# A change to a kernel

A Trainium2 kernel in Tile. Each change is traced through the code before it is run; then its result is given, and at the end why.

## The inputs

From the reference program:

~~~python
kernel_name = 'mk_macaron_d1_jaxref_r8_ac37a9'
_drawn_inputs = setup_inputs
def setup_inputs(seed: int=0):
    np.random.seed(seed)
    _w = jnp.asarray
    def _L0_attn_setup():
        import jax, jax.numpy as jnp
        import numpy as np
        D_MODEL = 128
        NUM_HEADS = 16
        D_K = D_MODEL // NUM_HEADS
        BATCH, SEQ = (2, 256)
        key = jax.random.key(seed)
        k = jax.random.split(key, 5)
        std = np.sqrt(2.0 / (D_MODEL + D_MODEL)).astype(np.float32)
        return {'x': jax.random.normal(k[0], (BATCH, SEQ, D_MODEL), dtype=jnp.float32), 'WQ': jax.random.normal(k[1], (D_MODEL, D_MODEL), dtype=jnp.float32) * std, 'WK': jax.random.normal(k[2], (D_MODEL, D_MODEL), dtype=jnp.float32) * std, 'WV': jax.random.normal(k[3], (D_MODEL, D_MODEL), dtype=jnp.float32) * std, 'WO': jax.random.normal(k[4], (D_MODEL, D_MODEL), dtype=jnp.float32) * std}
    _L0_attn_in = _L0_attn_setup()
    def _L0_ffn_setup():
        import jax, jax.numpy as jnp
        import numpy as np
        B, T, D, H, E, TOPK = (2, 256, 128, 256, 8, 2)
        key = jax.random.key(seed)
        ks = jax.random.split(key, 5)
        s_in = 1.0 / np.sqrt(D)
        s_hid = 1.0 / np.sqrt(H)
        return {'x': jax.random.normal(ks[0], (B, T, D), dtype=jnp.float32), 'gate_w': jax.random.normal(ks[1], (E, D), dtype=jnp.float32) * s_in, 'w1': jax.random.normal(ks[2], (E, H, D), dtype=jnp.float32) * s_in, 'w2': jax.random.normal(ks[3], (E, D, H), dtype=jnp.float32) * s_hid, 'w3': jax.random.normal(ks[4], (E, H, D), dtype=jnp.float32) * s_in}
    _L0_ffn_in = _L0_ffn_setup()
    _d = {'L0_attn_x': _L0_attn_in['x'], 'L0_attn_WQ': _L0_attn_in['WQ'], 'L0_attn_WK': _L0_attn_in['WK'], 'L0_attn_WV': _L0_attn_in['WV'], 'L0_attn_WO': _L0_attn_in['WO'], 'L0_ffn_gate_w': _L0_ffn_in['gate_w'], 'L0_ffn_w1': _L0_ffn_in['w1'], 'L0_ffn_w2': _L0_ffn_in['w2'], 'L0_ffn_w3': _L0_ffn_in['w3']}
    _x0 = _d['L0_attn_x']
    _d['L0_attn_x'] = jax.random.normal(jax.random.fold_in(jax.random.key(seed), 1), (16, 256, 128), dtype=_x0.dtype)
    del _x0
    return _d
def setup_inputs(seed=0):
    import zlib
    import numpy as np
    out = dict(_drawn_inputs(seed))
    spreads = {}
    factors = {}
    for name, (base, spread) in spreads.items():
        noise = np.random.default_rng([zlib.crc32(name.encode()), seed]).standard_normal(out[name].shape)
        drawn = base * np.exp(spread * noise) if base else spread * noise
        out[name] = jnp.asarray(drawn.astype(out[name].dtype))
    for name, factor in factors.items():
        out[name] = (out[name] * factor).astype(out[name].dtype)
    return out
~~~

## The kernel

This version passes the check below. Parts that the changes do not touch are left out, as marked.

~~~python
import itertools
from contextlib import ExitStack
from types import SimpleNamespace
import concourse.bass as bass
import concourse.tile as tile
from concourse import mybir
from concourse.bass import ts
from concourse.masks import make_identity
from concourse._compat import with_exitstack
FP = mybir.dt.float32
BF = mybir.dt.bfloat16
I32 = mybir.dt.int32
AF = mybir.ActivationFunctionType
ALU = mybir.AluOpType
AX = mybir.AxisListType
PSUM = bass.MemoryType.PSUM
P = 128
NB, SEQ, D = 16, 256, 128
NH, DK = 16, 8
NE, NHID = 8, 256
NHC = NHID // P
NG = NH // 4
SET = (0, 0, 0, 1)
FROM = ((0,) * 4, (DK,) * 4, (2 * DK,) * 4, (0, 0, DK, DK))
TOP = (24, 25, 26, 27)
BLK = 512
NBLK = NB * SEQ // BLK
TPB = BLK // P
NT = NB * SEQ // P
EPS = 1e-5
HT = NT // 2
JG = 3
NJG = 13
class InTurn:
    def __init__(self, *pools):
        self.pools = itertools.cycle(pools)
    def tile(self, *args, **kwargs):
        return next(self.pools).tile(*args, **kwargs)
class Part:
    def __init__(self, first, blocks, scratch):
        self.first, self.blocks = first, blocks
        self.ht = blocks * TPB
        self.nj = 2 * self.ht + NE - 1
        self.ng = -(-self.nj // JG)
        self.x, self.y = scratch
MASKED = -1e30
# ... lines 47 to 60 left out
):
    nc = tc.nc
    const = ctx.enter_context(tc.tile_pool(name="const", bufs=1))
    xpool = ctx.enter_context(tc.tile_pool(name="xpool", bufs=1))
    tpool = ctx.enter_context(tc.tile_pool(name="tpool", bufs=2))
    work = ctx.enter_context(tc.tile_pool(name="work", bufs=2))
    small = ctx.enter_context(tc.tile_pool(name="small", bufs=6))
# ... lines 68 to 79 left out
    for t in range(NBLK):
        xs.append(xpool.tile([P, TPB, D], FP, tag=f"x{t}", name=f"x{t}"))
    def load_x(*blocks):
        for t in blocks:
            nc.sync.dma_start(
                out=xs[t], in_=x[ts(t, BLK), :].rearrange("(c p) d -> p c d", p=P)
            )
    def scratch(name, blocks):
        rows = Part(0, blocks, (None, None)).nj * P
        return tuple(tc.dram_tile([rows, D], FP, name=f"{name}_{s}") for s in "xy")
    places = [scratch(f"rows{i}", n) for i, n in enumerate((1, 3, 4))]
    ZW = 16
    zeros = const.tile([P, ZW * D], FP)
    nc.vector.memset(zeros, 0.0)
    def clear(i, queue=nc.sync):
        rows = places[i][0].rearrange("(p c) d -> p (c d)", p=P)
        n = rows.shape[1]
        for at in range(0, n, ZW * D):
            w = min(ZW * D, n - at)
            queue.dma_start(out=rows[:, at : at + w], in_=zeros[:, 0:w])
    gw_sb = const.tile([D, NE], FP)
# ... lines 101 to 104 left out
    w13_sb = const.tile([D, NE, 2, NHID], FP)
    w2_sb = const.tile([P, NHC, NE, D], FP)
    w13_f = w13_sb.rearrange("d e w h -> d (e w h)")
    w2_f = w2_sb.rearrange("p c e d -> p (c e d)")
    for n, w in enumerate((w1, w3)):
        nc.sync.dma_start(out=w13_sb[:, :, n, :], in_=w.rearrange("d (e h) -> d e h", h=NHID))
    nc.sync.dma_start(out=w2_sb, in_=w2)
    clear(1)
    load_x(4, 5, 6, 7)
    wq_in = const.tile([D, NG, 4, 32], FP)
    wk_in = const.tile([D, NG, 4, 32], FP)
    wv_sb = const.tile([D, D], FP)
    wo_sb = const.tile([D, D], FP)
# ... lines 118 to 121 left out
    ident = const.tile([P, P], FP)
    make_identity(nc, ident)
    neg_half = const.tile([P, TPB], FP)
    nc.gpsimd.memset(neg_half, -0.5)
    rank = const.tile([P, HT, NE], FP)
    for e in range(NE):
        nc.gpsimd.memset(rank[:, :, e], float(NE - e))
    ones_b = const.tile([P, P], BF)
    nc.vector.memset(ones_b, 1.0)
    before_f = const.tile([P, P], FP)
    nc.gpsimd.memset(before_f, 1.0)
    nc.gpsimd.affine_select(
        out=before_f,
        in_=before_f,
        compare_op=ALU.is_gt,
        fill=0.0,
        base=0,
        pattern=[[1, P]],
        channel_multiplier=-1,
    )
    before_b = const.tile([P, P], BF)
    nc.vector.tensor_copy(before_b, before_f)
    zero8 = const.tile([P, NE], FP)
    nc.vector.memset(zero8, 0.0)
    scans = []
    for i in range(2):
        sc = const.tile([P, NE + HT, NE], FP, tag=f"scan{i}", name=f"scan{i}")
        nc.vector.memset(sc, 0.0)
        scans.append(sc)
    jgrid_i = const.tile([1, NJG * 4, NE], I32)
    nc.gpsimd.iota(
        jgrid_i, pattern=[[JG, NJG], [1, 4], [0, NE]], base=0, channel_multiplier=0
    )
    jgrid = const.tile([1, NJG * 4, NE], FP)
    nc.vector.tensor_copy(jgrid, jgrid_i)
    logits = const.tile([P, NT, NE], FP)
    placed, mpads, tops, vaugs = [], [], [], []
    def cleared(shape, tag):
        t = const.tile(shape, FP, tag=tag, name=tag)
        names = " ".join("abcd"[: len(shape) - 1])
        nc.scalar.copy(t.rearrange(f"p {names} -> p ({names})"), zeros[:, 0:1024])
        return t
    def value_columns(i):
        vaugs.append(cleared([P, 2, NH, 32], f"vaug{i}"))
    def value_ones(i):
        va = vaugs[i]
        va6 = va.rearrange("p k (j m i) c -> p (k j) m i c", j=2, m=2)
        for m in range(2):
            nc.gpsimd.memset(va6[:, :, m, :, 16 * m + DK], 1.0)
    for i in range(2):
        mpads.append(cleared([P, 2, NG, 4, 32], f"mpad{i}")[:, :, 0 : NG // 2])
        tops.append(const.tile([P, NG, 4, 3], FP, tag=f"top{i}", name=f"top{i}"))
    for i in range(2):
        value_columns(i)
    def moments(t):
        return finished(moments_in_steps(t))
    def finished(steps):
        while True:
            try:
                next(steps)
            except StopIteration as e:
                return e.value
    def moments_in_steps(t):
        xt = xs[t]
        st = small.tile([P, TPB, 6], FP, tag="bnst", name="st")
        mv = small.tile([P, TPB, 2], FP, tag="bnmv", name="mv")
        for c in range(TPB):
            if c == TPB // 2:
                yield
            nc.vector.bn_stats(st[:, c, :], xt[:, c, :])
            nc.vector.bn_aggr(mv[:, c, :], st[:, c, :])
        ve = small.tile([P, TPB], FP, tag="ve", name="ve")
        nc.vector.tensor_scalar(ve, mv[:, :, 1], EPS, None, ALU.add)
        rstd = small.tile([P, TPB], FP, tag="rstd", name="rstd")
        nc.gpsimd.tensor_tensor(rstd, ve, neg_half, ALU.pow)
        return mv, rstd
    def normed_by(t, mv, rstd):
        return finished(normed_in_steps(t, mv, rstd))
    def normed_in_steps(t, mv, rstd):
        xn = xpool.tile([P, TPB, D], FP, tag=f"xn{t}", name=f"xn{t}")
        for c in range(TPB):
            if c == TPB // 2:
                yield
            nc.vector.tensor_scalar(
                xn[:, c, :],
                xs[t][:, c, :],
                mv[:, c, 0:1],
                rstd[:, c : c + 1],
                ALU.subtract,
                ALU.mult,
            )
        return xn
    def normed_by_scalar(t, mv, rstd, shared=False):
        less = small.tile([P, TPB], FP, tag="less", name="less")
        nc.vector.scalar_tensor_tensor(less, mv[:, :, 0], -1.0, rstd, ALU.mult, ALU.mult)
        xn = xpool.tile([P, TPB, D], FP, tag=f"xn{t}", name=f"xn{t}")
        for c in range(TPB):
            if shared and c >= TPB // 2:
                nc.vector.tensor_scalar(
                    xn[:, c, :],
                    xs[t][:, c, :],
                    mv[:, c, 0:1],
                    rstd[:, c : c + 1],
                    ALU.subtract,
                    ALU.mult,
                )
                continue
            nc.scalar.activation(
                xn[:, c, :],
                xs[t][:, c, :],
                AF.Identity,
                scale=rstd[:, c : c + 1],
                bias=less[:, c : c + 1],
            )
        return xn
    def norm_in_steps(t):
        mv, rstd = yield from moments_in_steps(t)
        yield
        return (yield from normed_in_steps(t, mv, rstd))
    def transposed(t, xn, ps, cuts=1):
        pt = ps.tile([P, BLK], FP, tag="misc", name="pt")
        for c in range(TPB):
            nc.tensor.transpose(pt[:, ts(c, P)], xn[:, c, :], ident)
        xnT = tpool.tile([D, BLK], FP, tag=f"xnT{t % 2}", name=f"xnT{t}")
        for h in range(cuts):
            w = BLK // cuts
            nc.scalar.copy(xnT[:, ts(h, w)], pt[:, ts(h, w)])
        return xnT
    untaken = {}
    def gate_logits(t, xnT, ps, late=False):
        pl = ps.tile([P, TPB, NE], FP, tag="misc", name="pl")
        for c in range(TPB):
            nc.tensor.matmul(
                out=pl[:, c, :], lhsT=xnT[:, ts(c, P)], rhs=gw_sb, start=True, stop=True
            )
        untaken[t] = pl
        if not late:
            take_logits(t)
    def take_logits(t):
        nc.vector.tensor_copy(logits[:, ts(t, TPB), :], untaken.pop(t))
    def route(part, ps):
        return finished(route_in_steps(part, ps))
    def route_in_steps(part, ps):
        ht = part.ht
        full = [P, ht, NE]
        lg = logits[:, part.first * TPB : part.first * TPB + ht, :]
        def new(name, shape=full, dt=FP, bufs=2):
            if ht in shape:
                at = shape.index(ht)
                big = work.tile(
                    shape[:at] + [HT] + shape[at + 1 :], dt, tag=f"g_{name}", name=name, bufs=bufs
                )
                return big[tuple([slice(None)] * at + [slice(0, ht)])]
            return work.tile(shape, dt, tag=f"g_{name}", name=name, bufs=bufs)
        def over(v):
            return v.unsqueeze(2).to_broadcast(full)
        def first_max(v, n):
            m = new(f"m{n}", [P, ht])
            nc.vector.tensor_reduce(m, v, AX.X, ALU.max)
            r = new(f"r{n}")
            nc.vector.tensor_tensor(r, v, over(m), ALU.is_equal)
            nc.vector.tensor_tensor(r, r, rank[:, 0:ht, :], ALU.mult)
            rm = new(f"rm{n}", [P, ht])
            nc.vector.tensor_reduce(rm, r, AX.X, ALU.max)
            hot = new(f"hot{n}")
            nc.vector.tensor_tensor(hot, r, over(rm), ALU.is_equal)
            return m, hot
        m1, hot1 = first_max(lg, 1)
        yield
        rest = new("rest")
        nc.vector.scalar_tensor_tensor(rest, hot1, -3.0e38, lg, ALU.mult, ALU.add)
        m2, hot2 = first_max(rest, 2)
        yield
        both = new("both", full, BF)
        nc.vector.tensor_tensor(both, hot1, hot2, ALU.add)
        d = new("d", [P, ht])
        nc.vector.tensor_tensor(d, m2, m1, ALU.subtract)
        ex = new("ex", [P, ht])
        nc.scalar.activation(ex, d, AF.Exp)
        bf = both.rearrange("p t e -> p (t e)")
        yield
        pc = ps.tile([P, ht, NE], FP, tag="misc", name="pc")
        nc.tensor.matmul(
            out=pc.rearrange("p t e -> p (t e)"), lhsT=ones_b, rhs=bf, start=True, stop=True
        )
        pos = ps.tile([P, ht, NE], FP, tag="misc", name="pos")
        nc.tensor.matmul(
            out=pos.rearrange("p t e -> p (t e)"), lhsT=before_b, rhs=bf, start=True, stop=True
        )
        src = scans[0]
        nc.vector.tensor_copy(src[:, NE : NE + ht, :], pc)
        place = new("place")
        nc.vector.tensor_copy(place, pos)
        yield
        for n in range((ht - 1).bit_length()):
            dst = scans[(n + 1) % 2]
            s = 1 << n
            nc.vector.tensor_tensor(
                dst[:, NE : NE + ht, :],
                src[:, NE : NE + ht, :],
                src[:, NE - s : NE - s + ht, :],
                ALU.add,
            )
            src = dst
        yield
        count = src[:, NE + ht - 1, :]
        ci = new("ci", [P, NE], I32)
        nc.vector.tensor_scalar(ci, count, float(P - 1), None, ALU.add)
        nc.vector.tensor_scalar(ci, ci, 7, None, ALU.arith_shift_right)
        nt = new("nt", [P, NE])
        nc.vector.tensor_copy(nt, ci)
        upto = new("upto", [P, NE])
        nc.vector.tensor_tensor_scan(upto, nt, zero8, 0.0, ALU.add, ALU.add)
        base = new("base", [P, NE])
        nc.vector.tensor_tensor(base, upto, nt, ALU.subtract)
        row = new("row")
        nc.vector.scalar_tensor_tensor(
            row,
            base.unsqueeze(1).to_broadcast(full),
            float(P),
            src[:, NE - 1 : NE - 1 + ht, :],
            ALU.mult,
            ALU.add,
        )
        nc.vector.tensor_tensor(row, row, place, ALU.add)
        yield
        rows = new("rows", [P, 2, ht])
        pick = new("pick")
        for n, hot in enumerate((hot1, hot2)):
            nc.vector.tensor_tensor(pick, hot, row, ALU.mult)
            nc.vector.tensor_reduce(rows[:, n, :], pick, AX.X, ALU.add)
        rowi = new("rowi", [P, 2, ht], I32, bufs=3)
        nc.vector.tensor_copy(rowi, rows)
        yield
        grid = [1, part.ng * 4, NE]
        past = work.tile([1, NJG * 4, NE], FP, tag="g_past", name="past")[:, 0 : part.ng * 4, :]
        nc.vector.tensor_tensor(
            past,
            jgrid[:, 0 : part.ng * 4, :],
            upto[0:1, :].unsqueeze(1).to_broadcast(grid),
            ALU.is_ge,
        )
        ej = work.tile([1, NJG * 4], FP, tag="g_ej", name="ej")[:, 0 : part.ng * 4]
        nc.vector.tensor_reduce(ej, past, AX.X, ALU.add)
        eji = work.tile([1, NJG * 4], I32, tag="g_eji", name="eji", bufs=3)
        nc.vector.tensor_scalar(eji[:, 0 : part.ng * 4], ej, float(NE - 1), None, ALU.min)
        den = new("den", [P, ht])
        nc.vector.tensor_scalar(den, ex, 2.0, 2.0, ALU.mult, ALU.add)
        c = new("c", [P, 2, ht], bufs=3)
        nc.vector.reciprocal(c[:, 0, :], den)
        nc.vector.tensor_tensor(c[:, 1, :], ex, c[:, 0, :], ALU.mult)
        return rowi, eji, c
    def scatter(part, xns, rowi):
        key = f"scatter{groups[0]}"
        groups[0] += 1
        for t in range(part.ht):
            for n in range(2):
                i = nc.gpsimd.indirect_dma_start(
                    out=part.x,
                    out_offset=bass.IndirectOffsetOnAxis(ap=rowi[:, n, t : t + 1], axis=0),
                    in_=xns[part.first + t // TPB][:, t % TPB, :],
                    in_offset=None,
                )
                apart(i, key)
                yield
    groups = [0]
    def apart(i, key):
        tc.declare_no_dep(i.ins, group=key, reason="rows of their own")
        tc.add_to_no_dep_group(key, i.ins)
    def experts(part, eji):
        loaded, xTs, gs, es, ws = {}, {}, {}, {}, {}
        ys = {}
        def tiles(g):
            return min(JG, part.nj - g * JG)
        def load(g):
            xg = work.tile([P, JG, D], FP, tag="xg", name="xg", bufs=3)
            n = tiles(g)
            nc.sync.dma_start(
                out=xg[:, 0:n, :],
                in_=part.x[g * JG * P : (g * JG + n) * P, :].rearrange("(c p) d -> p c d", p=P),
            )
            loaded[g] = xg
        def turn(g):
# ... lines 405 to 411 left out
            px = made.banks.x.tile([P, JG, P], FP, tag="x", name="px")
            xg = loaded.pop(g)
            for c in range(tiles(g)):
                nc.tensor.transpose(px[:, c, :], xg[:, c, :], ident)
            xT = work.tile([D, JG, P], FP, tag="xgT", name="xgT", bufs=2)
            nc.scalar.copy(xT[:, 0 : tiles(g), :], px[:, 0 : tiles(g), :])
            xTs[g] = xT
        def weigh(j):
            g, c = divmod(j, JG)
            wt = work.tile([D, 2 * NHC, P], FP, tag="wt", name="wt", bufs=3)
            nc.vector.tensor_copy(
                wt.rearrange("d k h -> d (k h)"),
                w13_f[:, bass.ds(es[g][c] * (2 * NHID), 2 * NHID)],
            )
            ws[j] = wt
        def hidden(j):
            g, c = divmod(j, JG)
            ph = made.banks.h.tile([P, 2, NHC, P], FP, tag="h", name="ph")
            wt = ws.pop(j)
            for k in range(2 * NHC):
                nc.tensor.matmul(
                    out=ph[:, k // NHC, k % NHC, :],
                    lhsT=wt[:, k, :],
                    rhs=xTs[g][:, c, :],
                    start=True,
                    stop=True,
                )
            gt = work.tile([P, NHC, P], FP, tag="gt", name="gt", bufs=4)
            if made.by_tanh:
                nc.scalar.activation(gt, ph[:, 0], AF.Tanh, scale=0.5)
            else:
                nc.scalar.activation(gt, ph[:, 0], AF.Silu)
            gs[j] = gt
            return ph
        def gated(j, ph):
            gt = gs[j]
            if made.by_tanh:
                nc.vector.scalar_tensor_tensor(gt, gt, 1.0, ph[:, 0], ALU.add, ALU.mult)
                nc.vector.scalar_tensor_tensor(gt, gt, 0.5, ph[:, 1], ALU.mult, ALU.mult)
            else:
                nc.vector.tensor_tensor(gt, gt, ph[:, 1], ALU.mult)
        def project(j):
            g, c = divmod(j, JG)
            if c == 0:
                ys[g] = made.banks.y.tile([P, JG, D], FP, tag="y", name="py")
            gt = gs.pop(j)
            for hc in range(NHC):
                nc.tensor.matmul(
                    out=ys[g][:, c, :],
                    lhsT=gt[:, hc, :],
# ... lines 462 to 465 left out
            if c == tiles(g) - 1:
                n = c + 1
                yg = work.tile([P, JG, D], FP, tag="yg", name="yg", bufs=3)
# ... lines 469 to 475 left out
        def fetch():
            load(0)
            load(1)
        def begin(banks):
            made.banks = banks
            turn(0)
            weigh(0)
            weigh(1)
            made.begun = True
        def run():
            for j in range(part.nj + 2):
                made.at = j
                ph = hidden(j) if j < part.nj else None
                if j < part.nj and j % JG == 0:
                    g = j // JG
                    if g + 2 < part.ng:
# ... lines 492 to 503 left out
    def combine(part, rowi, c, after_block):
        late = []
        def add():
            t, n, yt = late.pop(0)
            b, k = divmod(t, TPB)
            xt = xs[part.first + b]
            nc.vector.scalar_tensor_tensor(
                xt[:, k, :], yt, c[:, n, t : t + 1], xt[:, k, :], ALU.mult, ALU.add
            )
            if k == TPB - 1 and n == 1:
                after_block(part.first + b)
        for t in range(part.ht):
            for n in range(2):
                yt = work.tile([P, D], FP, tag="yt", name="yt", bufs=8)
# ... lines 518 to 529 left out
    tick = const.tile([P, 1], FP)
    def every_other(transfers):
        for _ in transfers:
            yield
            yield
    def psum(stack, name, bufs, side=None):
        return stack.enter_context(tc.tile_pool(name=name, bufs=bufs, space=PSUM, side=side))
    def expert_banks(stack, one, hidden, side=None):
        return SimpleNamespace(
            x=psum(stack, "ps_x", one, side),
            h=psum(stack, "ps_h", hidden, side),
            y=psum(stack, "ps_y", one, side),
        )
    def manual():
        return tc.manual_schedule(
            engines={
                mybir.EngineType.PE,
                mybir.EngineType.Pool,
                mybir.EngineType.DVE,
                mybir.EngineType.Activation,
            }
        )
    pools = {}
# ... lines 553 to 556 left out
        side=(0, 0),
# ... lines 558 to 561 left out
        ahead=True,
    ):
        following = None
        def transfer():
            nc.gpsimd.memset(tick, 0.0)
            return next(beside, done)
# ... lines 568 to 603 left out
    def attention(after):
        NP = NH // 2
        normed, ahead, xns, routes = {}, {}, {}, []
        qps, kps, qms = {}, {}, {}
        moves = []
        routing = [False]
        def ready(t):
            ahead[t] = yield from norm_in_steps(t)
            yield
        def project(b):
# ... lines 614 to 617 left out
            qp = qps[b] = work.tile([P, NG, SEQ], FP, tag="qp", name="qp", bufs=3)
            kp = kps[b] = work.tile([P, 2, SEQ], FP, tag="kp", name="kp", bufs=3)
            def columns(i, pp):
                nc.tensor.matmul(out=pp, lhsT=placed[i], rhs=xT, start=True, stop=True)
            def both():
                pp = pools["side"].tile([P, SEQ], FP, tag="misc", name="ppb")
                columns(2, pp)
                nc.scalar.activation(qp[:, NG - 1, :], pp, AF.Copy, scale=q_own[:, NG - 1 : NG])
                for to, of in ((0, P // 2), (P // 2, 0)):
                    to, of = slice(to, to + P // 2), slice(of, of + P // 2)
                    nc.scalar.activation(
                        kp[to, 1, :], pp[of, :], AF.Identity, bias=k_bias[to, 1:2]
                    )
            pp = pools["side"].tile([P, SEQ], FP, tag="misc", name="ppq")
# ... lines 632 to 635 left out
            pp = pools["side"].tile([P, SEQ], FP, tag="misc", name="ppk")
# ... lines 637 to 642 left out
            pv = pools["side"].tile([P, 2, D], FP, tag="misc", name="pv")
# ... lines 644 to 666 left out
        def second_scores(b, p, s):
            j, i0 = p // 2, 2 * (p % 2)
            qm, kp = qms[b], kps[b]
            for to, k, q in ((slice(0, 128), 1, slice(128, 256)), (slice(128, 384), 0, slice(0, 256))):
                for u in range(2):
                    r = slice(32 * (i0 + u), 32 * (i0 + u) + 32)
                    nc.tensor.matmul(
# ... lines 674 to 676 left out
                        start=True,
                        stop=True,
                    )
                yield
        def maxima(b, p, s):
            j, i0 = p // 2, 2 * (p % 2)
            for u in range(2):
                nc.tensor.matmul(
                    out=s[u][:, 128:384], lhsT=ident_b, rhs=mask_qk, start=False, stop=True
                )
            for u in range(2):
# ... lines 688 to 693 left out
        def weights(s):
            pT = work.tile([P, 2, 384], FP, tag="pT", name="pT", bufs=5)
            nc.scalar.activation(pT, s[:, :, 0:384], AF.Exp, scale=DK**-0.5)
            for u in range(2):
                nc.gpsimd.affine_select(
                    out=pT[:, u, 0:256].rearrange("p (n q) -> p n q", q=P),
                    in_=pT[:, u, 0:256].rearrange("p (n q) -> p n q", q=P),
# ... lines 701 to 707 left out
        def scores(b, p):
            s2 = pools["second"].tile([P, 2, 512], FP, tag="w", name="sw") if b >= 0 else None
            s1 = None
            if b + 1 < NB:
                s1 = [pools["first"].tile([P, 512], FP, tag="m", name="sm", bufs=pools["banks"]) for _ in range(2)]
            one = first_scores(b + 1, p ^ 1, s1) if s1 is not None else iter(())
            two = second_scores(b, p, s2) if s2 is not None else iter(())
            for _ in range(2):
                next(one, None)
                next(two, None)
            if s1 is not None:
                maxima(b + 1, p ^ 1, s1)
            return weights(s2) if s2 is not None else None
        def gather_tops(b, jj):
            m, top = mpads[b % 2], tops[b % 2]
            def cols(q):
                return m[:, q, jj, :, TOP[2 * jj] : TOP[2 * jj] + 2].rearrange("p i j -> p j i")
            g = slice(2 * jj, 2 * jj + 2)
            nc.vector.tensor_tensor(cols(1), top[:, g, :, 0], top[:, g, :, 1], ALU.max)
            nc.vector.tensor_copy(cols(0), top[:, g, :, 2])
        def fold(b, jj):
            m = mpads[b % 2]
            if jj == 0:
                qms[b] = work.tile([P, NG, SEQ], FP, tag="qm", name="qm")
            pm = pools["side"].tile([P, SEQ], FP, tag="misc", name="pm")
            for q in range(2):
                nc.tensor.transpose(
                    pm[:, ts(q, P)], m[:, q, jj, :, :].rearrange("p i c -> p (i c)"), ident
                )
            for j in range(2 * jj, 2 * jj + 2):
                nc.vector.scalar_tensor_tensor(
# ... lines 739 to 741 left out
                    qps[b][:, j, :],
                    ALU.mult,
                    ALU.add,
                )
        def values(b, j, pTs, o):
            va = vaugs[b % 3]
            for kt, at, q in ((0, slice(128, 384), slice(0, 256)), (1, slice(0, 128), slice(128, 256))):
                for i in range(4):
                    nc.tensor.matmul(
                        out=o[32 * i : 32 * i + 32, j // 2, q],
                        lhsT=va[:, kt, 4 * j + i, :],
                        rhs=pTs[i // 2][:, i % 2, at],
                        start=(j % 2 == 0 and kt == 0),
                        stop=(j % 2 == 1 and kt == 1),
                    )
        def finish(b, o):
            oT = work.tile([P, 2, SEQ], FP, tag="oT", name="oT")
            nc.scalar.copy(oT, o)
            yield
            pq = pools["side"].tile([P, 2, 2, P], FP, tag="misc", name="pq")
            for q in range(2):
                for jj in range(2):
                    nc.tensor.transpose(pq[:, q, jj, :], oT[:, jj, ts(q, P)], ident)
            heads = pq.rearrange("p q j (i m c) -> p (q j) i m c", i=4, m=2)
            rc = small.tile([P, 4, 4, 2], FP, tag="rc", name="rc")
            nc.vector.reciprocal(rc, heads[:, :, :, :, DK])
            on = work.tile([P, 2, D], FP, tag="on", name="on")
            on6 = on.rearrange("p q (j m i c) -> p (q j) m i c", j=2, m=2, i=4)
            for m in range(2):
                nc.vector.tensor_tensor(
                    on6[:, :, m, :, :],
                    heads[:, :, :, m, 0:DK],
                    rc[:, :, :, m].unsqueeze(3).to_broadcast([P, 4, 4, DK]),
                    ALU.mult,
                )
            yield
            pt = pools["side"].tile([D, SEQ], FP, tag="misc", name="pt_o")
            for q in range(2):
                nc.tensor.transpose(pt[:, ts(q, P)], on[:, q, :], ident)
            onT = work.tile([D, SEQ], FP, tag="onT", name="onT")
            nc.scalar.copy(onT, pt)
            yield
            po = pools["side"].tile([P, 2, D], FP, tag="misc", name="po")
            for q in range(2):
                nc.tensor.matmul(
                    out=po[:, q, :], lhsT=onT[:, ts(q, P)], rhs=wo_sb, start=True, stop=True
                )
            xb = xs[b // 2][:, ts(b % 2, 2), :]
            nc.vector.tensor_tensor(xb, xb, po, ALU.add)
            if b % 2:
                t = b // 2
                yield
                xn = yield from norm_in_steps(t)
                yield
                xnT = transposed(t, xn, pools["side"])
                yield
                gate_logits(t, xnT, pools["side"])
                xns[t] = xn
                h = len(routes)
                part = after[h]
                if t == part.first + part.blocks - 1:
                    routing[0] = True
                    yield
                    routes.append((yield from route_in_steps(part, pools["side"])))
                    routing[0] = False
                    moves[0] = itertools.chain(
                        moves[0], scatter(part, xns, routes[h][0])
                    )
        coming_blocks = [None]
        def opening():
            yield from ready(0)
            for b in range(2):
                yield from project(b)
            coming_blocks[0] = ready(1)
            for _ in range(3):
                next(coming_blocks[0])
                yield
            for p in range(NP):
                scores(-1, p)
                yield
            gather_tops(0, 0)
            yield
            fold(0, 0)
        def steps(transfers, last_batch):
            moves.append(every_other(transfers))
            PROJECT = ((3, 5, 6, 7), (1, 3, 7))
            VALUES = (1, 3)
            BLOCK = ((0,), (3, 6, 7))
            ENDED = ((2, 3, 4, 6, 7), (2, 3, 4))
            OLDER = ((), (0, 4, 5, 6))
            ended, older, last = iter(()), iter(()), None
            coming = iter(())
            for b in range(NB):
                odd = b % 2
                valued, coming = coming, project(b + 2) if b + 2 < NB else iter(())
                if odd and b + 3 < NB:
                    coming_blocks[0] = ready((b + 3) // 2)
                o = None
                pTs = []
                next_tile = None
                for p in range(NP):
                    if b == NB - 1 and p == 0:
                        next_tile = last_batch()
                    pTs.append(scores(b, p))
                    next(moves[0], None)
                    if p == 0:
                        gather_tops(b, 1)
                        if last is not None:
                            values(b - 1, NG - 1, *last)
                            older = itertools.chain(older, ended)
                            ended = finish(b - 1, last[1])
                            next(ended)
                    if p == 1:
                        fold(b, 1)
                    if p == 4 and b + 1 < NB:
                        gather_tops(b + 1, 0)
                    if p == 5 and b + 1 < NB:
                        fold(b + 1, 0)
                    if p in ENDED[odd]:
                        next(ended, None)
                    if p in OLDER[odd] or routing[0] or b == NB - 1:
                        next(older, None)
                    if p in PROJECT[odd]:
# ... lines 865 to 867 left out
                    if p in BLOCK[odd]:
                        next(coming_blocks[0], None)
                    if next_tile is not None:
                        next_tile()
                    if p and p % 2 == 0:
                        if o is None:
                            o = pools["out"].tile([P, 2, SEQ], FP, tag="o", name="o")
# ... lines 875 to 878 left out
            next(ending)
            return itertools.chain(older, ended, ending)
        return opening, steps, routes, moves
    ahead = [Part(0, 1, places[0]), Part(1, 3, places[1]), Part(4, 4, places[2])]
    after = [Part(0, 4, places[2]), Part(4, 3, places[1]), Part(7, 1, places[0])]
    stats, xns, xnTs, routes = {}, {}, {}, []
    def normed(t):
        xns[t] = normed_by_scalar(t, *stats[t])
    with tc.tile_pool(name="ps_first", bufs=8, space=PSUM) as ps:
        def turned(t, cuts=1):
            xnTs[t] = transposed(t, xns[t], ps, cuts)
        def gate(t):
            gate_logits(t, xnTs[t], ps, late=True)
        def some(steps, n):
            for _ in range(n):
                next(steps)
        stats[0] = moments(0)
        m1 = moments_in_steps(1)
        next(m1)
        xns[0] = normed_by_scalar(0, *stats[0], shared=True)
        stats[1] = finished(m1)
        turned(0, 2)
        gate(0)
        stats[2] = moments(2)
        normed(1)
        turned(1)
        gate(1)
        m3 = moments_in_steps(3)
        next(m3)
        normed(2)
        take_logits(0)
        first = route_in_steps(ahead[0], ps)
        some(first, 3)
        stats[3] = finished(m3)
        some(first, 2)
        turned(2)
        gate(2)
        normed(3)
        some(first, 2)
        turned(3)
        gate(3)
        take_logits(1)
        take_logits(2)
        routes.append(finished(first))
        take_logits(3)
        for _ in scatter(ahead[0], xns, routes[0][0]):
            nc.gpsimd.memset(tick, 0.0)
        value_columns(2)
        second_route = route_in_steps(ahead[1], ps)
        some(second_route, 7)
        routes.append(finished(second_route))
        second = scatter(ahead[1], xns, routes[1][0])
        for n in range(6):
            next(second)
            nc.gpsimd.memset(tick, 0.0)
            if n % 2 and n < 4:
                t = ahead[2].first + n // 2
                stats[t] = moments(t)
    beginning.close()
    ident_b = const.tile([P, P], BF)
    mask_f = const.tile([P, P], FP)
    mask_two = const.tile([P, 2, P], BF)
    mask_qk = mask_two.rearrange("p i c -> p (i c)")
    own4 = const.tile([P, 4], FP)
    k_bias = const.tile([P, 2], FP)
    q_own = const.tile([P, NG], FP)
    top_own = const.tile([P, NG], FP)
    def constants():
        nc.vector.tensor_copy(ident_b, ident)
        nc.gpsimd.memset(mask_f, 0.0)
        nc.gpsimd.affine_select(
            out=mask_f,
            in_=mask_f,
# ... lines 952 to 962 left out
        for j in range(NG):
            nc.vector.tensor_reduce(top_own[:, j : j + 1], ident[:, TOP[j] :: 32], AX.X, ALU.add)
        nc.vector.tensor_reduce(k_bias[:, 0:1], top_own[:, 0:3], AX.X, ALU.add, negate=True)
        nc.vector.tensor_reduce(k_bias[:, 1:2], top_own[:, 3:4], AX.X, ALU.add, negate=True)
        yield
        for j in range(NG):
            for i in range(4):
                own = rows4[:, i, FROM[j][i] : FROM[j][i] + DK]
                nc.vector.tensor_reduce(own4[:, i : i + 1], own, AX.X, ALU.add)
            nc.vector.tensor_reduce(q_own[:, j : j + 1], own4, AX.X, ALU.add)
            yield
        for i in range(3):
            value_ones(i)
        w_sb = const.tile([D, 3, 4, 32], FP, tag="w_placed", name="w_placed")
        nc.gpsimd.memset(w_sb, 0.0)
        for n, w_in in enumerate((wq_in, wk_in)):
            for j in range(NG - 1):
                at = FROM[j][0]
                nc.gpsimd.tensor_copy(w_sb[:, n, :, at : at + DK], w_in[:, j, :, 0:DK])
            for h in range(2):
                at, to = FROM[NG - 1][2 * h], 2 * (h ^ n)
                nc.gpsimd.tensor_copy(
                    w_sb[:, 2, to : to + 2, at : at + DK],
                    w_in[:, NG - 1, 2 * h : 2 * h + 2, 0:DK],
                )
            yield
        for n in range(3):
            placed.append(w_sb[:, n].rearrange("d i c -> d (i c)"))
    def others():
        part = ahead[2]
        blocks = range(part.first, part.first + part.blocks)
        for s in range(part.blocks + 2):
            t = part.first + s
            if t in blocks:
                normed(t)
            if t + 2 in blocks:
                stats[t + 2] = moments(t + 2)
            if t - 1 in blocks:
                xnTs[t - 1] = transposed(t - 1, xns[t - 1], pools["side"])
            if t - 2 in blocks:
                gate_logits(t - 2, xnTs[t - 2], pools["side"])
            if s == part.blocks:
                clear(2, nc.scalar)
            yield
        routes.append((yield from route_in_steps(part, pools["side"])))
    def following(moves):
        while True:
            if next(moves[0], 0) is None:
                yield
            elif len(left_routes) == len(after):
                return
            else:
                yield
    def back(part, route, after_block):
        return combine(part, route[0], route[2], after_block)
    def store(t):
        nc.sync.dma_start(
            out=out[ts(t, BLK), :].rearrange("(c p) d -> p c d", p=P), in_=xs[t]
        )
    none = lambda t: None
    opening, steps, left_routes, left_moves = attention(after)
    tiles = experts(ahead[0], routes[0][1])
    tiles = experts_of(
        tiles,
# ... lines 1027 to 1029 left out
        rate=lambda j: 2,
        then=lambda: experts(ahead[1], routes[1][1]),
    )
    tiles = experts_of(
        tiles,
        scatter(ahead[2], xns, routes[2][0]),
        constants(),
        rate=lambda j: 2,
        then=lambda: experts(ahead[2], routes[2][1]),
    )
    experts_of(
        tiles,
        itertools.chain(back(ahead[0], routes[0], none), back(ahead[1], routes[1], none)),
        opening(),
        (2, 1),
        pulls=lambda j: int(j >= 14),
    )
    left, right = ExitStack(), ExitStack()
    pools["second"] = psum(left, "ps_s", 1, "left")
    pools["out"] = psum(left, "ps_o", 1, "left")
    one = psum(left, "ps_m", 1, "left")
    pools["first"], pools["banks"] = psum(right, "ps_f", 1, "right"), 3
    pools["side"] = InTurn(one, psum(right, "ps_m2", 1, "right"))
    opened = ExitStack()
    behind = []
    def last_batch():
        right.close()
        pools["side"] = one
        behind.append(experts(after[0], left_routes[0][1]))
        behind[0].by_tanh = True
        behind[0].fetch()
        behind[0].begin(expert_banks(opened, 1, 2, "right"))
        return lambda: next(behind[0].tiles)
# ... lines 1063 to 1079 left out
        ahead=False,
# ... lines 1081 to 1085 left out
        ahead=False,
# ... lines 1087 to 1089 left out
def kernel(**inputs):
# ... lines 1091 to 1093 left out
    def given(name):
        return np.asarray(inputs[f"L0_{name}"])
    def heads(w):
        padded = np.zeros((D, NH, 32), w.dtype)
        padded[:, :, :DK] = w.reshape(D, NH, DK)
        return padded.reshape(D, NH * 32)
# ... lines 1100 to 1112 left out
    for name, a in laid.items():
        a = np.ascontiguousarray(a)
        arrays[f"in_{name}"] = a
        args.append(
            nc.dram_tensor(f"in_{name}", a.shape, mybir.dt.from_np(a.dtype), kind="ExternalInput").ap()
        )
    args.append(nc.dram_tensor("out_y", (NB * SEQ, D), FP, kind="ExternalOutput").ap())
# ... lines 1120 to 1124 left out
~~~

## The check

Each version is built for the chip and then run in the instruction-level simulator with its race detector on. The run must end, and the outputs must be finite and agree with the reference within bounds. A version can fail by a data race, a semaphore race, a deadlock, NaN or inf, wrong values, a read of memory that it has not written, or a refusal by the build. The simulator fills memory that was never written with NaN and refuses most reads of bytes that still belong to an earlier tile. Tile gives a tile its slot at its first write; tiles of one tag take their slots in the order in which the code first writes them, while other ready work may be reordered; a deadlock over slots is found when the kernel is built.

## Change 1, to the kernel above

~~~diff
--- before.py
+++ after.py
@@ -140,14 +140,16 @@
         channel_multiplier=-1,
     )
     before_b = const.tile([P, P], BF)
-    nc.vector.tensor_copy(before_b, before_f)
+    nc.vector.tensor_scalar(before_b, before_f, -1.0, None, ALU.add)
     zero8 = const.tile([P, NE], FP)
     nc.vector.memset(zero8, 0.0)
-    scans = []
-    for i in range(2):
-        sc = const.tile([P, NE + HT, NE], FP, tag=f"scan{i}", name=f"scan{i}")
-        nc.vector.memset(sc, 0.0)
-        scans.append(sc)
+    goes_on = {}
+    for blocks in (1, 3, 4):
+        n = blocks * TPB
+        go = const.tile([P, NE, n], FP, tag=f"goes_on{n}", name=f"goes_on{n}")
+        nc.gpsimd.memset(go.rearrange("p e t -> p (e t)"), 1.0)
+        nc.gpsimd.memset(go[:, :, 0], 0.0)
+        goes_on[n] = go.rearrange("p e t -> p (e t)")
     jgrid_i = const.tile([1, NJG * 4, NE], I32)
     nc.gpsimd.iota(
         jgrid_i, pattern=[[JG, NJG], [1, 4], [0, NE]], base=0, channel_multiplier=0
@@ -195,20 +197,19 @@
         rstd = small.tile([P, TPB], FP, tag="rstd", name="rstd")
         nc.gpsimd.tensor_tensor(rstd, ve, neg_half, ALU.pow)
         return mv, rstd
-    def normed_by(t, mv, rstd):
-        return finished(normed_in_steps(t, mv, rstd))
     def normed_in_steps(t, mv, rstd):
+        less = small.tile([P, TPB], FP, tag="less", name="less")
+        nc.vector.scalar_tensor_tensor(less, mv[:, :, 0], -1.0, rstd, ALU.mult, ALU.mult)
         xn = xpool.tile([P, TPB, D], FP, tag=f"xn{t}", name=f"xn{t}")
         for c in range(TPB):
             if c == TPB // 2:
                 yield
-            nc.vector.tensor_scalar(
+            nc.scalar.activation(
                 xn[:, c, :],
                 xs[t][:, c, :],
-                mv[:, c, 0:1],
-                rstd[:, c : c + 1],
-                ALU.subtract,
-                ALU.mult,
+                AF.Identity,
+                scale=rstd[:, c : c + 1],
+                bias=less[:, c : c + 1],
             )
         return xn
     def normed_by_scalar(t, mv, rstd, shared=False):
@@ -261,7 +262,7 @@
         nc.vector.tensor_copy(logits[:, ts(t, TPB), :], untaken.pop(t))
     def route(part, ps):
         return finished(route_in_steps(part, ps))
-    def route_in_steps(part, ps):
+    def route_in_steps(part, ps, fine=False, placed_at=None):
         ht = part.ht
         full = [P, ht, NE]
         lg = logits[:, part.first * TPB : part.first * TPB + ht, :]
@@ -280,51 +281,37 @@
             nc.vector.tensor_reduce(m, v, AX.X, ALU.max)
             r = new(f"r{n}")
             nc.vector.tensor_tensor(r, v, over(m), ALU.is_equal)
+            if fine:
+                yield
             nc.vector.tensor_tensor(r, r, rank[:, 0:ht, :], ALU.mult)
             rm = new(f"rm{n}", [P, ht])
             nc.vector.tensor_reduce(rm, r, AX.X, ALU.max)
             hot = new(f"hot{n}")
             nc.vector.tensor_tensor(hot, r, over(rm), ALU.is_equal)
             return m, hot
-        m1, hot1 = first_max(lg, 1)
+        m1, hot1 = yield from first_max(lg, 1)
         yield
         rest = new("rest")
         nc.vector.scalar_tensor_tensor(rest, hot1, -3.0e38, lg, ALU.mult, ALU.add)
-        m2, hot2 = first_max(rest, 2)
+        m2, hot2 = yield from first_max(rest, 2)
         yield
-        both = new("both", full, BF)
+        bf = work.tile([P, NE * HT], BF, tag="g_both", name="both")[:, 0 : NE * ht]
+        both = bf.rearrange("p (e t) -> p t e", e=NE)
         nc.vector.tensor_tensor(both, hot1, hot2, ALU.add)
         d = new("d", [P, ht])
         nc.vector.tensor_tensor(d, m2, m1, ALU.subtract)
         ex = new("ex", [P, ht])
         nc.scalar.activation(ex, d, AF.Exp)
-        bf = both.rearrange("p t e -> p (t e)")
         yield
-        pc = ps.tile([P, ht, NE], FP, tag="misc", name="pc")
-        nc.tensor.matmul(
-            out=pc.rearrange("p t e -> p (t e)"), lhsT=ones_b, rhs=bf, start=True, stop=True
-        )
-        pos = ps.tile([P, ht, NE], FP, tag="misc", name="pos")
-        nc.tensor.matmul(
-            out=pos.rearrange("p t e -> p (t e)"), lhsT=before_b, rhs=bf, start=True, stop=True
-        )
-        src = scans[0]
-        nc.vector.tensor_copy(src[:, NE : NE + ht, :], pc)
-        place = new("place")
-        nc.vector.tensor_copy(place, pos)
+        pp = (ps or pools["side"]).tile([P, 2, NE * ht], FP, tag="misc", name="pc")
+        for n, w in enumerate((ones_b, before_b)):
+            nc.tensor.matmul(out=pp[:, n, :], lhsT=w, rhs=bf, start=True, stop=True)
+        sums = work.tile([P, NE * HT], FP, tag="g_sums", name="sums")[:, 0 : NE * ht]
+        nc.vector.tensor_tensor_scan(sums, goes_on[ht], pp[:, 0, :], 0.0, ALU.mult, ALU.add)
+        ahead = work.tile([P, NE * HT], FP, tag="g_ahead", name="ahead")[:, 0 : NE * ht]
+        nc.vector.tensor_tensor(ahead, sums, pp[:, 1, :], ALU.add)
         yield
-        for n in range((ht - 1).bit_length()):
-            dst = scans[(n + 1) % 2]
-            s = 1 << n
-            nc.vector.tensor_tensor(
-                dst[:, NE : NE + ht, :],
-                src[:, NE : NE + ht, :],
-                src[:, NE - s : NE - s + ht, :],
-                ALU.add,
-            )
-            src = dst
-        yield
-        count = src[:, NE + ht - 1, :]
+        count = sums[:, ht - 1 :: ht]
         ci = new("ci", [P, NE], I32)
         nc.vector.tensor_scalar(ci, count, float(P - 1), None, ALU.add)
         nc.vector.tensor_scalar(ci, ci, 7, None, ALU.arith_shift_right)
@@ -334,24 +321,27 @@
         nc.vector.tensor_tensor_scan(upto, nt, zero8, 0.0, ALU.add, ALU.add)
         base = new("base", [P, NE])
         nc.vector.tensor_tensor(base, upto, nt, ALU.subtract)
+        yield
         row = new("row")
         nc.vector.scalar_tensor_tensor(
             row,
             base.unsqueeze(1).to_broadcast(full),
             float(P),
-            src[:, NE - 1 : NE - 1 + ht, :],
+            ahead.rearrange("p (e t) -> p t e", e=NE),
             ALU.mult,
             ALU.add,
         )
-        nc.vector.tensor_tensor(row, row, place, ALU.add)
-        yield
         rows = new("rows", [P, 2, ht])
         pick = new("pick")
         for n, hot in enumerate((hot1, hot2)):
+            if fine and n:
+                yield
             nc.vector.tensor_tensor(pick, hot, row, ALU.mult)
             nc.vector.tensor_reduce(rows[:, n, :], pick, AX.X, ALU.add)
         rowi = new("rowi", [P, 2, ht], I32, bufs=3)
         nc.vector.tensor_copy(rowi, rows)
+        if placed_at is not None:
+            placed_at(rowi)
         yield
         grid = [1, part.ng * 4, NE]
         past = work.tile([1, NJG * 4, NE], FP, tag="g_past", name="past")[:, 0 : part.ng * 4, :]
@@ -361,6 +351,8 @@
             upto[0:1, :].unsqueeze(1).to_broadcast(grid),
             ALU.is_ge,
         )
+        if fine:
+            yield
         ej = work.tile([1, NJG * 4], FP, tag="g_ej", name="ej")[:, 0 : part.ng * 4]
         nc.vector.tensor_reduce(ej, past, AX.X, ALU.add)
         eji = work.tile([1, NJG * 4], I32, tag="g_eji", name="eji", bufs=3)
@@ -802,11 +794,12 @@
                 if t == part.first + part.blocks - 1:
                     routing[0] = True
                     yield
-                    routes.append((yield from route_in_steps(part, pools["side"])))
+                    def move(rowi):
+                        moves[0] = itertools.chain(moves[0], scatter(part, xns, rowi))
+                    routes.append(
+                        (yield from route_in_steps(part, None, True, move))
+                    )
                     routing[0] = False
-                    moves[0] = itertools.chain(
-                        moves[0], scatter(part, xns, routes[h][0])
-                    )
         coming_blocks = [None]
         def opening():
             yield from ready(0)
@@ -910,7 +903,7 @@
         first = route_in_steps(ahead[0], ps)
         some(first, 3)
         stats[3] = finished(m3)
-        some(first, 2)
+        some(first, 1)
         turned(2)
         gate(2)
         normed(3)
@@ -925,7 +918,7 @@
             nc.gpsimd.memset(tick, 0.0)
         value_columns(2)
         second_route = route_in_steps(ahead[1], ps)
-        some(second_route, 7)
+        some(second_route, 6)
         routes.append(finished(second_route))
         second = scatter(ahead[1], xns, routes[1][0])
         for n in range(6):
~~~

### Trace

1. The diff, hunk by hunk.
 - `before_b` becomes `before_f - 1`, in BF.
 - `scans` is removed. `goes_on` gives three const tiles [P, 8, n] for n = 4, 12, 16.
 - `normed_by` is removed, and `normed_in_steps` moves from DVE to ACT with a new `less` tile.
 - `route_in_steps` gains `fine` and `placed_at`, and `first_max` becomes a generator.
 - `both` becomes expert-major, in tag `g_both`. `pc` and `pos` merge into one `misc` PSUM tile. A scan with tags `g_sums` and `g_ahead` replaces the doubling.
 - `row` reads `ahead`, and the yields move.
 - In `finish`, `move` appends the scatter from inside the route, before the route returns. The two `some` counts drop by one.

2. `before_b`. The select keeps 1 where column q > partition p and puts 0 elsewhere. After adding -1 it holds 0 for q > p and -1 for q <= p, both exact in bf16. The matmul therefore gives minus the count of chosen tokens at p >= q, which is (tokens before q) minus (tile total). Does `ahead` allow for the sign? `sums` is the inclusive total over tiles, so `sums + pp[:, 1]` = totals of earlier tiles + tokens before q. That is exactly the old `src[NE-1...] + place`.

3. `goes_on`. The key is `ht`: 1, 3 and 4 blocks times TPB = 4 give 4, 12 and 16, and every Part has 1, 3 or 4 blocks. The memset writes all n*8 elements to 1.0, then column t = 0 of each expert to 0. Both run on GpSimd over the same partitions, each core on its own share, and Tile orders the later DVE reads. No byte is left unwritten.

4. Layout of `both`. `bf` is [P, 8*ht], cut from a tile of 128 columns. The view `"p (e t) -> p t e"` writes element (t, e) at e*ht + t. With ht = 12 that runs from 0 to 95, all 96 columns that the matmul reads.

5. PSUM. `pp` is 2*8*16*4 = 1024 bytes at ht = 16, inside one 2 KiB bank. Two matmuls with `start=True` go to that bank. Does the second harm the first? The Trainium skill's PSUM page says the first matmul of a group clears the written bits over the bank and leaves data alone; the first group is one finished matmul, so its numbers stay. Each DVE instruction takes only one PSUM tensor: the scan reads `goes_on` (SBUF) and `pp[:, 0]`, and the add reads `sums` and `pp[:, 1]`. Outputs go to SBUF.

6. The scan. state = state * go + pp. For expert 0, t = 0: 0*0 + c0 = c0; t = 1: c0 + c1. At the first column of expert 1, go = 0 drops the carry. The last, e = 7, t = ht-1, holds expert 7's total. `sums[:, ht - 1 :: ht]` at ht = 4 picks 3, 7, ..., 31: eight columns. All integers are at most 4096, exact in fp32. `row` = base*128 + ahead, with the view giving (t, e) again.

7. The tile slots. `pp` is taken, written and read within one step, with no yield between. One `misc` slot instead of two shifts the turn of `InTurn`; every printed `misc` user in `finish`, `fold`, `transposed` and `gate_logits` reads within its step too. Project's remaining lines are left out. `ps or pools["side"]` resolves the pool at the moment of use, so a route that continues after `right.close()` takes the pool that `pools["side"]` then holds, not a closed pool. The local name `ahead` stays inside the function.

8. Space. Removed: scans 2*768 = 1536 bytes and `g_place` 2*512. Added: 128 + 384 + 512 = 1024, and `g_sums`, `g_ahead` 2*2*512 = 2048. Net growth is 512 bytes per partition; `less` existed already. The total cannot be formed.

9. `normed_in_steps`. `less` = -mean*rstd; ACT computes rstd*x + less, the same norm up to rounding. `less` has six slots and lives as long as `rstd`, which has the same number. Its scale and bias are [P, 1] operands. DVE writes `less` before ACT reads, across engines, and Tile adds the wait. ACT's later readers of `xn` get theirs the same way. A rounding difference could flip a near tie in the gating, but only at about 1e-7 of a logit.

10. Yields without `fine`. They fall after m1, m2, ex, ahead, base and rowi: six. The first route takes 3 + 1 + 2 = 6 and then `finished`; the second takes 6 and then `finished`. No `next` meets StopIteration. `take_logits(0)` still precedes the first step, and the logits of blocks 1 to 3 are taken before `second_route`.

11. Yields with `fine`. `placed_at` now comes after eight yields, where the append used to come after seven. Can `last_batch` at b = 15, p = 0 load `after[0].x` before all scatters are emitted? Block 3 ends with b = 7. `finish(7)` starts at b = 8, p = 0 (yield 1); `ENDED[0]` brings yields 2 to 6. At b = 9, `OLDER[1]` = (0, 4, 5, 6) brings 7 to 10, and the tenth has `routing[0]` true. Route yield 1 is at b = 9, p = 7, yields 2 to 9 at b = 10, p = 0 to 7. `move` runs on the way to yield 9, at b = 10, p = 7.

12. `next(moves[0], None)` runs once per p. From b = 11, p = 0 to b = 14, p = 7 there are 4*8 = 32 calls, and the scatter needs 16*2 = 32. It just fits. The earlier transfers must be over by then: 88 calls precede b = 11, and 32 gathers doubled take 64, plus the tail of `combine`, which is left out. The bound on those transfers is the same as before, 120 - 32 = 88, so the later append costs nothing there.

13. The route is appended at b = 11, p = 1, long before `left_routes[0][1]` is read. For the later parts, `following` returns only when `moves` is empty and all three routes are there; `move` now precedes the append, so neither can be missed. `steps` and `experts_of` are partly left out. `move` closes over `part` in its own `finish` frame. `rowi` keeps three slots for three parts.

14. Removed names: no printed line calls `normed_by` or reads `scans` or `place`.

15. Weighing. Index arithmetic, sign, scan reset and operand placement all close. The riskiest new access is the load of `after[0].x` at b = 15 against the last scatter, closed by `next(moves[0], None)` making exactly 32 calls after `move`. The remaining doubt lies in 512 bytes of growth and unseen lines. The forecast is a pass.

Verdict before the run: it passes the check (chance of passing: 87 in 100).

### Result

The version passed the check. It also gave the right result on a Trainium2 chip.

## Why change 1 passed

A near version was refused by the build:

~~~text
StopIteration: (AP(tensor=Tile(name='rowi_341', shape=VecI64([128, 2, 16]), dtype=dt.int32, base_partition=0, manual_sbuf_range=None, manual_base_name=None, donated_from=None), offset=0, ap=[[32, 128], [16, 2], [1, 4]], const_val=None, runtime_checks=(), dep_tracking_offset=None), AP(tensor=Tile(name='eji_347', shape=VecI64([128, 52]), dtype=dt.int32, base_partition=0, manual_sbuf_range=None, manual_base_name=None, donated_from=None), offset=0, ap=[[52, 1], [1, 52]], const_val=None, runtime_checks=(), dep_tracking_offset=None), AP(tensor=Tile(name='c_351', shape=VecI64([128, 2, 16]), dtype=dt.float32, base_partition=0, manual_sbuf_range=None, manual_base_name=None, donated_from=None), offset [cut]
~~~

From that version to this one:

~~~diff
--- before.py
+++ after.py
@@ -304,5 +304,5 @@
         nc.scalar.activation(ex, d, AF.Exp)
         yield
-        pp = ps.tile([P, 2, NE * ht], FP, tag="misc", name="pc")
+        pp = (ps or pools["side"]).tile([P, 2, NE * ht], FP, tag="misc", name="pc")
         for n, w in enumerate((ones_b, before_b)):
             nc.tensor.matmul(out=pp[:, n, :], lhsT=w, rhs=bf, start=True, stop=True)
@@ -798,5 +798,5 @@
                         moves[0] = itertools.chain(moves[0], scatter(part, xns, rowi))
                     routes.append(
-                        (yield from route_in_steps(part, pools["side"], True, move))
+                        (yield from route_in_steps(part, None, True, move))
                     )
                     routing[0] = False
@@ -904,5 +904,5 @@
         some(first, 3)
         stats[3] = finished(m3)
-        some(first, 2)
+        some(first, 1)
         turned(2)
         gate(2)
@@ -919,5 +919,5 @@
         value_columns(2)
         second_route = route_in_steps(ahead[1], ps)
-        some(second_route, 7)
+        some(second_route, 6)
         routes.append(finished(second_route))
         second = scatter(ahead[1], xns, routes[1][0])
~~~

The change could most easily have broken where generators are advanced by counted calls. The old `route_in_steps` had seven yields. Without `fine` the new one has six: after m1, m2, `ex`, `ahead`, `base` and `rowi`. In this version `some(first, 3)`, `some(first, 1)` and `some(first, 2)` make six calls, and `finished(first)` takes the return. `some(second_route, 6)` does the same for the second route.

The near version kept 3 + 2 + 2 = 7 calls. The seventh `next` ran to `return rowi, eji, c`. `some` catches nothing, so StopIteration left the builder with that tuple. The message shows it: `rowi` has pattern `[16, 2], [1, 4]`, so ht = 4, the route of `ahead[0]`. `some(second_route, 7)` would likely have ended alike (not run).

The rule comes from the code and the message: a generator with n yields allows n bare `next` calls, and for these two routes it is `finished` that catches the end.

The new arithmetic holds too. `before_b` of 0 and -1 gives tokens before minus tile total, and the inclusive `sums` restores it. `goes_on` zeroes the carry at each expert's first column. The PSUM tile holds at most 1024 bytes.

The trace in hindsight. The forecast was right. Step 10 decided it: six yields, 3 + 1 + 2 and 6 calls, no StopIteration. The near version's message confirms that count.

Step 7 is false in "every printed `misc` user in `finish`, `fold`, `transposed` and `gate_logits` reads within its step too": with `late=True` the read of `pl` waits for `take_logits`. `ps_first` has eight slots; block 3's `pl` is the ninth `misc` tile and reuses the slot of block 0's `pt`, already copied. Step 6's "All integers are at most 4096" is too low for `row`: with padded tiles, at most 39 at ht = 16, it can exceed 4096 but is bounded by 4991, still exact in fp32.

Step 12 rested on left-out lines for the earlier transfers, and step 7 noted project's. The pass settles the 512 bytes of growth and the exact fit of 32 calls in this build.

To carry over. When a change adds, removes or moves yields in a generator that callers advance by fixed counts, recount the yields for each flag value and compare them with the calls made before the one that catches the end. Count also the later calls that must drain whatever the generator appends.
